# Causal multi-query attention block with modulated norms and top-2 expert mixture

A Trainium2 kernel in raw Bass, and a series of changes to it. Each change is traced through the code, then its result is given.

The kernel walks 8 tiles of 128 tokens, and each tile has 16 steps, one per head pair and batch, partly inside hardware loops. The tensor engine computes scores into `S`, transposes the probabilities through `bankA` and `bankB`, and uses `o_ps` for attention output, next-tile queries and expert products. The scalar engine takes exponentials and copies turned probabilities to `PT`; the vector engine takes row minima, copies the rest, scales outputs and adds expert products into `y`; gpsimd adds most residuals and forms most row factors. Side stages such as norms, keys, router and bias run at fixed steps, with a tail for the last two tiles. Everything is ordered by counting semaphores, among them `fullA`/`freeA`, `fullB`/`freeB`, `o_full`/`o_free`, `y_added` and `summed`.

## The inputs

The reference program's inputs, by name, type and shape:

~~~text
L0_attn_x: float32 [2, 1024, 128]
L0_attn_Wq: float32 [128, 1024]
L0_attn_Wkv: float32 [128, 128]
L0_attn_Wo: float32 [1024, 128]
L0_ffn_gate_w: float32 [8, 128]
L0_ffn_expert_w: float32 [8, 128, 128]
L0_ffn_expert_b: float32 [8, 128]
L0_c: float32 [2, 128]
L0_wmod: float32 [128, 768]
~~~

## The kernel

This version passes the check below. Parts that the changes do not touch are left out, as marked.

~~~python
import numpy as np
import concourse.bass as bass
from concourse import mybir
from contextlib import ExitStack
B, N, DIM = 2, 1024, 128
HEADS, DH = 16, 64
HALF = DH // 2
EXPERTS, TOPK = 8, 2
T = 128
TILES = N // T
PAIRS = HEADS // 2
STEPS = PAIRS * B
TOTAL = TILES * STEPS
BANK = 512
SCALE = float(DH) ** -0.5
EPS = 1e-5
MASKED = 3.0e38
SA, CA, GA, SB, CB, GB = range(6)
LOOPS = ((2, 8), (10, 14))
def blocks(j):
    return j + 1
def uses(j):
    return 1 if blocks(j) <= 4 else 2
def first_part(j):
    return blocks(j) if uses(j) == 1 else min(blocks(j) - 2, 4)
ACT_ALONE = 1
def stages(j, step):
    table = {
        0: [("kv", j + 1)],
        1: [("wo", j - 1), ("comb_T", j - 2)],
        9: [("norm2_T", j - 1), ("k_T", j + 1)],
        14: [("norm1_T", j + 2), ("router", j - 1)],
        15: [("bias", j - 2)],
    }
    if j == 0:
        table[0] = [("kv", 1), ("q_second", 0)]
    return [(name, t) for name, t in table.get(step, []) if 0 <= t < TILES]
HEAD = [("norm1_T", 0), ("kv", 0), ("q_first", 0), ("k_T", 0), ("norm1_T", 1)]
TAIL = [("comb_T", TILES - 2), ("bias", TILES - 2), ("norm2_T", TILES - 1), ("router", TILES - 1),
        ("comb_T", TILES - 1), ("bias", TILES - 1)]
FILLS = {"norm1_T": (0, 1), "kv": (0, 1), "q_first": (1, 1), "q_second": (1, 1), "k_T": (1, 0),
# ... lines 42 to 46 left out
    def stage(name, t):
        nonlocal a, b
        at_stage[name, t] = (a, b)
        a, b = a + FILLS[name][0], b + FILLS[name][1]
# ... lines 51 to 61 left out
AT_STEP, AT_STAGE = ledger()
RSTD = {(1, 0): 1, (1, 1): 2}
# ... lines 64 to 68 left out
RSTD[2, TILES - 1] = len(RSTD) + 1
def added(t, n):
    return n + (t * (STEPS + B) + B)
def summed_before(t, expert, b):
    return ((t - (TILES - 2)) * EXPERTS + expert) * B + b
def bank_counts(j, step):
    if isinstance(step, tuple):
        step, first = step
        a, b = AT_STEP[j, first]
        return (step - first) * uses(j) + a, (step - first) * uses(j) + b
    return AT_STEP[j, step]
# ... lines 80 to 85 left out
def score_chunks(j):
    width = blocks(j) * T
    if width % BANK == T and width > BANK:
        return T, [(0, BANK - T), (BANK - T, width)]
    return 0, [(c, min(c + BANK, width)) for c in range(0, width, BANK)]
def build(nc, x, wq, wkv, wo, gate, expert_w, expert_b, c_t, wmod,
          cos_q, sin_q, cos_k, sin_k, ident, mask, out):
    f32, f32r, bf16, u32 = mybir.dt.float32, mybir.dt.float32r, mybir.dt.bfloat16, mybir.dt.uint32
    ALU, ACT, AX = mybir.AluOpType, mybir.ActivationFunctionType, mybir.AxisListType
    ctx = ExitStack()
    with ctx:
        def sb(name, shape, dt=f32):
            return ctx.enter_context(nc.sbuf_tensor(name, shape, dt))
        def bank(name, shape):
            return ctx.enter_context(nc.psum_tensor(name, shape, f32))
        def sem(name):
            return ctx.enter_context(nc.semaphore(name))
# ... lines 103 to 151 left out
        P = [sb(f"P{i}", [T, N]) for i in range(2)]
        PT = [[sb(f"PT{i}{h}", [T, N]) for h in range(2)] for i in range(2)]
# ... lines 154 to 175 left out
        S = [bank(f"S{h}", [T, N]) for h in range(2)]
# ... lines 177 to 180 left out
        o_out, o_query, o_expert, o_recip = (o_ps[:, i * T:(i + 1) * T] for i in range(4))
        def last_bank(t, half, b):
            if t == TILES - 1:
                return S[b][:, half * BANK:(half + 1) * BANK]
            return (S[half][:, BANK:2 * BANK], (o_ps, q_ps)[half][:])[b]
        def halves_swapped(columns):
            (pitch, parts), (_, n) = columns.ap
            return bass.AP(tensor=columns.tensor, offset=columns.offset + HALF,
                           ap=[[pitch, parts], [DH, n // DH], [-HALF, 2], [1, HALF]])
# ... lines 190 to 215 left out
        least_ready = [sem("least_even"), sem("least_odd")]
        probs = [sem("probs_even"), sem("probs_odd")]
        o_full = sem("o_full")
        o_free = sem("o_free")
        recips_ready = sem("recips_ready")
        rows_ready = sem("rows_ready")
        cols_ready = sem("cols_ready")
        wo_last = sem("wo_last")
        attn_last = sem("attn_last")
        x1_last = sem("x1_last")
        products = sem("products")
        summed = sem("summed")
        finishing = sem("finishing")
        out_last = sem("out_last")
        x1_ready = sem("x1_ready")
        sorted_ready = sem("sorted_ready")
        router_exp = sem("router_exp")
        comb_ready = sem("comb_ready")
        y_added = sem("y_added")
        y_ready = sem("y_ready")
        out_ready = sem("out_ready")
        stored = sem("stored")
        dve_link, pool_link = sem("dve_link"), sem("pool_link")
        block = ctx.enter_context(nc.Block())
        @block.sync
        def _(sp):
            x_v = x.rearrange("b (j p) d -> p b j d", p=T)
            for b in range(B):
                sp.dma_start(x_sb[:, b, 0:2, :], x_v[:, b, 0:2, :]).then_inc(loaded["x0"], 16)
            sp.dma_start(ident_sb[:], ident).then_inc(loaded["consts"], 16)
            sp.dma_start(wkv_sb[:], wkv).then_inc(loaded["w"], 16)
            tables = [(dst, src.rearrange("(j p) d -> p j d", p=T)) for dst, src in
                      ((cosk_sb, cos_k), (sink_sb, sin_k), (cosq_sb, cos_q), (sinq_sb, sin_q))]
            for dst, src in tables:
                sp.dma_start(dst[:, 0:1, :], src[:, 0:1, :]).then_inc(loaded["tables0"], 16)
            sp.dma_start(wq_sb[:], wq).then_inc(loaded["w"], 16)
            sp.dma_start(mask_sb[:], mask).then_inc(loaded["mask"], 16)
            for dst, src in tables:
                sp.dma_start(dst[:, 1:TILES, :], src[:, 1:TILES, :]).then_inc(loaded["tables"], 16)
            for b in range(B):
                sp.dma_start(x_sb[:, b, 2:TILES, :], x_v[:, b, 2:TILES, :]).then_inc(loaded["x1"], 16)
            sp.dma_start(wo_sb[:], wo.rearrange("(h p) d -> p h d", p=2 * DH)).then_inc(loaded["late"], 16)
            sp.dma_start(we_sb[:], expert_w).then_inc(loaded["late"], 16)
            sp.dma_start(gate_sb[:], gate).then_inc(loaded["late"], 16)
            sp.dma_start(eb_sb[:], expert_b).then_inc(loaded["late"], 16)
            def feed(j, hp, b, s):
                if not (isinstance(s, int) and s < 2):
                    sp.wait_ge(q_turned, s - 1)
                sp.dma_start(q_feed[b][:].bitcast(f32).rearrange("p h d -> p (h d)"),
                             q_split[:, j % 2, b].bitcast(f32).rearrange("p n h s d -> p (n h s d)")
                             [:, bass.ds(hp * 4 * DH, 4 * DH)]).then_inc(q_fed[b], 16)
            def store(t):
                for b in range(B):
                    if t == TILES - 1:
                        sp.wait_ge(out_last, b + 1)
                    else:
                        sp.wait_ge(out_ready, B * t + b + 1)
                    sp.dma_start(out[b, t * T:(t + 1) * T, :], (y_last if t == TILES - 1 else out_sb)[b][:]).then_inc(stored, 16)
            for j in range(TILES):
                if j >= 1:
                    sp.wait_ge(q_ready, (j - 1) * STEPS + 2)
                for b in range(B):
                    if j == 0:
                        sp.wait_ge(wide_ready, b + 1)
                    feed(j, 0, b, j * STEPS + b)
                if j >= 1:
                    sp.wait_ge(q_ready, (j - 1) * STEPS + PAIRS)
                with sp.Fori(1, PAIRS // 2) as hp:
                    for b in range(B):
                        feed(j, hp, b, hp * 2 + (j * STEPS + b))
                if j == 0:
                    sp.wait_ge(wide_ready, 4)
                else:
                    sp.wait_ge(q_ready, j * STEPS)
                with sp.Fori(PAIRS // 2, PAIRS) as hp:
                    for b in range(B):
                        feed(j, hp, b, hp * 2 + (j * STEPS + b))
                if j >= 3:
                    store(j - 3)
            for t in range(TILES - 3, TILES):
                store(t)
            sp.wait_ge(stored, 16 * B * TILES)
        @block.tensor
        def _(pe):
            def fill(free, count):
                if not (isinstance(count, int) and count < 1):
                    pe.wait_ge(free, count)
# ... lines 303 to 318 left out
                                     start=True, stop=False)
                    nc.tensor.matmul(S[h][:, at + c0:at + c1], qT[b][:, h, :], k_stack[:, 1, b, c0:c1],
                                     start=False, stop=(c1 < width))
                nc.tensor.matmul(S[h][:, at + width - T:at + width], ident_bf[:], mask_bf[:],
                                 start=False, stop=True).then_inc(scores[h], 1)
            def turn_probs(j, s, step, h):
                a, b = bank_counts(j, step)
                pe.wait_ge(probs[h], s + 1)
                nb = blocks(j)
                if uses(j) == 1:
                    chunks = [((bankA, bankB)[h], (fullA, fullB)[h], (freeA, freeB)[h], (a, b)[h], 0, nb)]
                else:
                    chunks = [(bankA, fullA, freeA, a + h, 0, first_part(j)),
                              (bankB, fullB, freeB, b + h, first_part(j), nb)]
                for bank_, full, free, count, k0, k1 in chunks:
                    fill(free, count)
                    for k in range(k0, k1):
                        last = nc.tensor.transpose(bank_[:, (k - k0) * T:(k - k0 + 1) * T],
                                                   P[h][:, k * T:(k + 1) * T], ident_sb[:])
                    last.then_inc(full, 1)
            def product_read(j, step):
                if isinstance(step, int) and step == 0:
                    if j >= 3:
                        pe.wait_ge(y_added, added(j - 3, STEPS))
                elif j >= 2:
                    pe.wait_ge(y_added, step + added(j - 2, 0))
            def side_work(j, s, step, hp, b, last_in_bank):
                if not (isinstance(s, int) and s < 1):
# ... lines 347 to 351 left out
                if j + 1 < TILES:
                    ins = nc.tensor.matmul(o_query, h1T[:, (j + 1) % 2, b, :], wq_sb[:, bass.ds(hp * 2 * DH, 2 * DH)],
                                           start=True, stop=True)
                    if last_in_bank:
                        ins.then_inc(o_full, 1)
                if j >= 2:
                    nc.tensor.matmul(o_expert, h2T[:, j % 2, b, :], we_sb[:, bass.ds(hp * DIM, DIM)],
                                     start=True, stop=True)
            def pv(j, s, step, b):
                pe.wait_ge(rows_ready, s + 1)
                nc.tensor.transpose(o_recip, recip_rows[b][:].rearrange("p h d -> p (h d)"), ident_sb[:])
                a_count, b_count = bank_counts(j, step)
                pe.wait_ge(freeA, a_count + uses(j))
                pe.wait_ge(freeB, b_count + uses(j))
                nb = blocks(j)
                for k in range(nb):
                    for h in range(2):
                        last = nc.tensor.matmul(o_out[h * DH:(h + 1) * DH, :], v_sb[:, b, k, :],
                                                PT[b][h][:, k * T:(k + 1) * T],
                                                start=(k == 0), stop=(k == nb - 1))
                last.then_inc(o_full, 1)
            def stage(name, t):
                a, b = AT_STAGE[name, t]
                if name == "norm1_T":
                    pe.wait_ge(normed1_ready, t + 1)
                    fill(freeB, b)
                    for i in range(B):
                        last = nc.tensor.transpose(bankB[:, i * T:(i + 1) * T], normed1[:, i, :], ident_sb[:])
                    last.then_inc(fullB, 1)
                elif name == "kv":
                    pe.wait_ge(freeB, AT_STAGE["norm1_T", t][1] + 1)
# ... lines 383 to 437 left out
            def last_products(t, half, b):
                if t == TILES - 1 and half == 1:
                    pe.wait_ge(summed, summed_before(t - 1, 4 * b + 3, 0) + 1)
                nc.tensor.matmul(last_bank(t, half, b), h2T[:, t % 2, b, :], we_sb[:, half * BANK:(half + 1) * BANK],
                                 start=True, stop=True).then_inc(products, 1)
            def last_projection(b, first, end):
                pe.wait_ge(o_free, TOTAL - 2)
                for hp in range(first, end):
                    last = nc.tensor.matmul(S[b][:, 0:DIM], oT[(TILES - 1) % 2][:, b, hp, :], wo_sb[:, hp, :],
                                            start=(hp == 0), stop=(hp == PAIRS - 1))
                if end == PAIRS:
                    last.then_inc(wo_last, 1)
            def one_step(j, step, at, hp, b, prev, nxt):
                s = step + j * STEPS
                if not (isinstance(s, int) and s + 2 >= TOTAL):
                    queries(s + 2, b)
                for h in range(2):
                    if nxt is not None:
                        qk(nxt, s + 1, 1 - b, h)
                    turn_probs(j, s, at, h)
                    if h == 0 and isinstance(s, int) and s == TOTAL - 1:
                        last_projection(0, 0, PAIRS - 1)
                side_work(j, s, step, hp, b, prev is None)
                if prev is not None:
                    pv(prev[0], s - 1, prev[1], 1 - b)
            pe.wait_ge(silu_ready, 1)
            for n, m in enumerate((SA, CA, SB, CB)):
                last = nc.tensor.matmul(bankA[:, n * B:(n + 1) * B], wmod_sb[:, m * DIM:(m + 1) * DIM],
                                        silu[:, 2, :], start=True, stop=True)
            last.then_inc(fullA, 1)
            pe.wait_ge(loaded["consts"], 16)
            pe.wait_ge(loaded["w"], 32)
# ... lines 470 to 480 left out
            ka, kb = AT_STAGE["k_T", 0]
            pe.wait_ge(freeA, ka + 1)
            pe.wait_ge(masks_ready, 1)
            qk(0, 0, 0, 0)
# ... lines 485 to 487 left out
            for j in range(TILES):
                for step in plan(j):
# ... lines 490 to 492 left out
                                at = hp * 2 + b
                                one_step(j, at, (at, step[0]), hp, b, (j, (at - 1, step[0])), j)
                        continue
                    prev = (j, step - 1) if step else ((j - 1, STEPS - 1) if j else None)
                    nxt = j if step < STEPS - 1 else (j + 1 if j + 1 < TILES else None)
                    if step == STEPS - 1 and nxt is not None:
                        pe.wait_ge(freeA, AT_STAGE["k_T", nxt][0] + 1)
                    one_step(j, step, step, step // 2, step % 2, prev, nxt)
                    if step == 0 and j == 1:
                        pe.wait_ge(loaded["late"], 64)
                    for name, t in stages(j, step):
                        stage(name, t)
            last_projection(1, 0, 3)
            pe.wait_ge(o_free, TOTAL - 1)
            last_projection(0, PAIRS - 1, PAIRS)
            pe.wait_ge(y_added, added(TILES - 3, STEPS))
            pv(TILES - 1, TOTAL - 1, STEPS - 1, 1)
            stage(*TAIL[0])
            last_projection(1, 3, PAIRS - 1)
            pe.wait_ge(o_free, TOTAL)
            last_projection(1, PAIRS - 1, PAIRS)
            stage(*TAIL[1])
            for b in range(B):
                last_products(TILES - 2, 0, b)
            last_products(TILES - 2, 1, 0)
            stage(*TAIL[2])
            last_products(TILES - 2, 1, 1)
            stage(*TAIL[3])
            pe.wait_ge(attn_last, B)
            for b in range(B):
                last_products(TILES - 1, 0, b)
            last_products(TILES - 1, 1, 0)
            stage(*TAIL[4])
            last_products(TILES - 1, 1, 1)
            stage(*TAIL[5])
        @block.scalar
        def _(act):
            act.dma_start(c_sb[:], c_t).then_inc(loaded["mod"], 16)
            act.dma_start(wmod_sb[:], wmod).then_inc(loaded["mod"], 16)
            def turn_queries(s, b):
                act.wait_ge(q_turned, s + 1)
                nc.scalar.copy(qT[b][:].rearrange("p h t -> p (h t)"), q_ps[:, 0:2 * T]).then_inc(qT_ready, 1)
            def keep_probs(j, s, at, b, h):
                a, bc = bank_counts(j, at)
                if uses(j) == 1 and h == 1:
                    if j < ACT_ALONE:
                        act.wait_ge(fullB, bc + 1)
                        if not (isinstance(s, int) and s < 2):
                            act.wait_ge(o_full, s)
                        nc.scalar.copy(PT[b][h][:, 0:blocks(j) * T], bankB[:, 0:blocks(j) * T]).then_inc(freeB, 1)
                    return
                cols = first_part(j) * T
                act.wait_ge(fullA, a + (h + 1))
                if not (isinstance(s, int) and s < 2):
                    act.wait_ge(o_full, s)
                nc.scalar.copy(PT[b][h][:, 0:cols], bankA[:, 0:cols]).then_inc(freeA, 1)
            def exponential(j, s, b, h, turned):
                act.wait_ge(least_ready[h], s + 1)
                if turned is not None:
                    act.wait_ge(*turned)
                width, at = blocks(j) * T, score_chunks(j)[0]
                nc.scalar.activation(P[h][:, 0:width], S[h][:, at:at + width], ACT.Exp,
                                     bias=least[:, h:h + 1], scale=-1.0,
                                     accum_out=sums[b][:, h:h + 1]).then_inc(probs[h], 1)
            def one_step(j, step, at, b, nxt):
                s = step + j * STEPS
                if not (isinstance(s, int) and s + 2 >= TOTAL):
                    turn_queries(s + 2, b)
                a, bb = bank_counts(j, at)
                for h in range(2):
                    keep_probs(j, s, at, b, h)
                    if nxt is not None:
                        if uses(j) == 1:
                            turned = ((fullA, a + 1), (fullB, bb + 1))[h]
                        else:
                            turned = (fullB, bb + (h + 1))
                        if not (isinstance(s, int) and s < 1):
                            act.wait_ge(recips_ready, s)
                        exponential(nxt, s + 1, 1 - b, h, turned)
            def stage(name, t):
                a, b = AT_STAGE[name, t]
                if name == "norm1_T":
                    act.wait_ge(fullB, b + 1)
                    if t == 0:
                        act.wait_ge(freeA, 1)
                    for i in range(B):
                        last = nc.scalar.activation(h1T[:, t % 2, i, :], bankB[:, i * T:(i + 1) * T], ACT.Identity,
                                                    bias=mod_cols[:, 0, i:i + 1], scale=mod_cols[:, 1, i:i + 1])
                    last.then_inc(freeB, 1)
                elif name == "norm2_T":
                    act.wait_ge(fullB, b + 1)
                    for i in range(B):
                        last = nc.scalar.activation(h2T[:, t % 2, i, :], bankB[:, i * T:(i + 1) * T], ACT.Identity,
                                                    bias=mod_cols[:, 2, i:i + 1], scale=mod_cols[:, 3, i:i + 1])
                    last.then_inc(freeB, 1)
                elif name == "q_first":
                    wide_highs(0)
                elif name == "router":
                    act.wait_ge(sorted_ready, t + 1)
                    for i in range(B):
                        last = nc.scalar.activation(e_sorted[:, i, :], sorted_l[:, i, :], ACT.Exp,
                                                    bias=neg_top[:, i:i + 1], accum_out=e_sum[:, i:i + 1])
                    last.then_inc(router_exp, 1)
                elif name == "k_T":
                    act.wait_ge(fullA, a + 1)
                    nc.scalar.copy(k_stack[:, :, :, t * T:(t + 1) * T],
                                   bankA[:].rearrange("p (s b t) -> p s b t", s=2, b=B)).then_inc(freeA, 1)
            def wide_highs(c):
                for i in range(B):
                    act.wait_ge(wide_sum, 2 * c + i + 1)
                    nc.scalar.copy(q_split[:, 0, i, 4 * c:4 * c + 4, :, 0, :].rearrange("p n h d -> p (n h) d"),
                                   wide_cos[:, i]).then_inc(wide_high, 1)
            act.wait_ge(halves_ready, 1)
            nc.scalar.activation(warm[:], minus_half[:], ACT.Exp)
            act.wait_ge(loaded["mod"], 32)
            nc.scalar.activation(silu[:, 0, :], c_sb[:], ACT.Exp, scale=-1.0).then_inc(silu_exp, 1)
            act.wait_ge(loaded["consts"], 16)
            nc.scalar.copy(ident_bf[:], ident_sb[:])
            nc.scalar.copy(ident_r[:], ident_sb[:])
            for name, t in HEAD[:-1]:
                stage(name, t)
                if name == "kv":
                    act.wait_ge(loaded["mask"], 16)
                    nc.scalar.copy(mask_bf[:], mask_sb[:]).then_inc(masks_ready, 1)
            turn_queries(0, 0)
            turn_queries(1, 1)
# ... lines 619 to 637 left out
        def _(dve):
            links = [0]
            def link(ins):
                links[0] += 1
                ins.then_inc(dve_link, 1)
                dve.wait_ge(dve_link, links[0])
            def smallest(j, s, h):
                dve.wait_ge(scores[h], s + 1)
                width, at = blocks(j) * T, score_chunks(j)[0]
                nc.vector.tensor_reduce(least[:, h:h + 1], S[h][:, at:at + width], AX.X, ALU.min)\
                    .then_inc(least_ready[h], 1)
            def keep_probs(j, s, at, b, h):
                _, bc = bank_counts(j, at)
                if (uses(j) == 1 and h == 0) or j < ACT_ALONE:
                    return
                first = 0 if uses(j) == 1 else first_part(j)
                cols = (blocks(j) - first) * T
                dve.wait_ge(fullB, bc + 1 if uses(j) == 1 else bc + (h + 1))
                if not (isinstance(s, int) and s < 2):
                    dve.wait_ge(o_full, s)
                nc.vector.tensor_copy(PT[b][h][:, first * T:first * T + cols], bankB[:, 0:cols]).then_inc(freeB, 1)
            def reciprocals(j, s, b):
                dve.wait_ge(probs[1], s + 1)
                if not (isinstance(s, int) and s < 2):
                    dve.wait_ge(rows_ready, s - 1)
                nc.vector.reciprocal(recips[b][:], sums[b][:]).then_inc(recips_ready, 1)
                if j == 0:
                    dve.wait_ge(recips_ready, s + 1)
                    nc.vector.tensor_copy(recip_rows[b][:], recips[b][:].unsqueeze(2).to_broadcast([T, 2, DH]))\
                        .then_inc(rows_ready, 1)
            def expert(j, step, hp, b):
                dve.wait_ge(y_added, step + (added(j - 2, 0) - 1))
                nc.vector.scalar_tensor_tensor(out=y[b][:], in0=o_expert, scalar=comb[j % 2][:, b, bass.ds(hp, 1)],
                                               in1=y[b][:], op0=ALU.mult, op1=ALU.add).then_inc(y_added, 1)
            def later(j):
                return uses(j) == 2
            def one_step(j, step, at, hp, b, nxt, prev, prev_hp, before):
                s = step + j * STEPS
                for h in range(2):
                    if nxt is not None:
                        smallest(nxt, s + 1, h)
                    keep_probs(j, s, at, b, h)
                    if h == 0 and before is not None:
                        expert(*before)
                reciprocals(j, s, b)
                outputs(j, step, s, hp, b, prev, prev_hp)
            def outputs(j, step, s, hp, b, prev, prev_hp):
                dve.wait_ge(o_full, s + 1)
                if prev is not None:
                    nc.vector.tensor_copy(recip_cols[:], o_recip).then_inc(cols_ready, 1)
# ... lines 688 to 692 left out
                if prev is not None:
                    dve.wait_ge(cols_ready, s)
                    nc.vector.tensor_tensor(oT[prev % 2][:, 1 - b].rearrange("p h t -> p (h t)")
                                            [:, bass.ds(prev_hp * T, T)],
                                            o_out, recip_cols[:], ALU.mult).then_inc(o_free, 1)
                if 2 <= j < TILES and not later(j) and not (isinstance(step, int) and step == 0):
                    expert(j, step, hp, b)
# ... lines 700 to 711 left out
            def norm1_stats(t):
                if t < TILES:
                    norm_stats(x_sb[:, :, t, :], stats, mean_var)
            def norm1(t):
                if t < TILES:
                    dve.wait_ge(rstd_ready, RSTD[1, t])
                    if t >= 1:
                        dve.wait_ge(fullB, AT_STAGE["norm1_T", t - 1][1] + 1)
                    normalise(x_sb[:, :, t, :], normed1, mean_var, rstd, normed1_ready)
            def norm2_stats(t):
                dve.wait_ge(x1_ready, t + 1)
                norm_stats(x_sb[:, :, t, :], stats2, mean_var2)
            def norm2(t):
                dve.wait_ge(rstd_ready, RSTD[2, t])
                normalise(x_sb[:, :, t, :], normed2, mean_var2, rstd2, normed2_ready)
# ... lines 727 to 732 left out
            def wide_low(c, i):
                dve.wait_ge(wide_high, 2 * c + i + 1)
                heads = q_split[:, 0, i, 4 * c:4 * c + 4]
                nc.vector.tensor_tensor(heads[:, :, :, 1, :].rearrange("p n h d -> p (n h) d"), wide_cos[:, i],
                                        heads[:, :, :, 0, :].rearrange("p n h d -> p (n h) d").bitcast(f32),
                                        ALU.subtract).then_inc(wide_ready, 1)
            def stage(name, t):
                a, b = AT_STAGE[name, t]
                if name == "kv":
                    dve.wait_ge(fullB, b + 1)
                    kv = bankB[:, 0:B * 2 * DH].rearrange("p (b d) -> p b d", b=B)
                    nc.vector.tensor_copy(v_sb[:, :, t, :], kv[:, :, DH:2 * DH])
                    if t >= 1:
                        dve.wait_ge(k_ready, t)
                    for i in range(B):
                        last = rope(bankB[:, i * 2 * DH:i * 2 * DH + DH], k_cos[:, i:i + 1], k_sin[:, i:i + 1],
                                    cosk_sb[:, t, :], sink_sb[:, t, :], 1)
                    last.then_inc(freeB, 1)
                elif name in ("q_first", "q_second"):
                    c = int(name == "q_second")
                    for i, (bank_, full, free, count) in enumerate(((bankA, fullA, freeA, a), (bankB, fullB, freeB, b))):
                        dve.wait_ge(full, count + 1)
                        if c == 1:
                            dve.wait_ge(wide_ready, i + 1)
                        rope(bank_[:], wide_cos[:, i], wide_sin[:, i], cosq_sb[:, 0, :], sinq_sb[:, 0, :], 8)\
                            .then_inc(free, 1)
                    if c == 0:
                        for i in range(B):
                            wide_low(0, i)
                elif name == "wo":
                    dve.wait_ge(fullA, a + 1)
                    nc.vector.tensor_tensor(attn[:], bankA[:, 0:B * DIM].rearrange("p (b d) -> p b d", b=B),
                                            gates[:, 0], ALU.mult).then_inc(freeA, 1)
                elif name == "router":
                    dve.wait_ge(fullA, a + 1)
                    nc.vector.tensor_copy(logits[:], bankA[:, 0:B * EXPERTS].rearrange("p (b e) -> p b e", b=B))\
                        .then_inc(freeA, 1)
                    dve.wait_ge(freeA, a + 1)
                    for i in range(B):
                        last = nc.vector.max(sorted_l[:, i, :], logits[:, i, :])
                    link(last)
                    nc.vector.tensor_scalar(neg_top[:], sorted_l[:, :, 0], -1.0, None, ALU.mult).then_inc(sorted_ready, 1)
                    for i in range(B):
                        last = nc.vector.max_index(top_idx[:, i, :], sorted_l[:, i, :], logits[:, i, :])
                    link(last)
                    link(nc.vector.tensor_copy(top_idx_f[:], top_idx[:]))
                elif name == "comb_T":
                    dve.wait_ge(fullB, b + 1)
                    nc.vector.tensor_copy(combT[:], bankB[0:EXPERTS, 0:B * T].rearrange("p (b t) -> p b t", b=B))\
                        .then_inc(freeB, 1)
                elif name == "bias":
                    dve.wait_ge(fullA, a + 1)
                    if t < TILES - 2:
                        dve.wait_ge(y_added, added(t, STEPS - (1 if later(t + 2) and t + 2 < TILES - 1 else 0)))
                        for i in range(B):
                            last = nc.vector.tensor_tensor(y[i][:], y[i][:], bankA[:, i * DIM:(i + 1) * DIM], ALU.add)
                    else:
                        for i in range(B):
                            last = nc.vector.tensor_copy(y[i][:], bankA[:, i * DIM:(i + 1) * DIM])
                    last.then_inc(freeA, 1)
                    dve.wait_ge(freeA, a + 1)
            def sum_products(t, first, end):
                for e in range(first, end):
                    for i in range(B):
                        n = summed_before(t, e, i)
                        if e % 4 == 0:
                            dve.wait_ge(products, (t - (TILES - 2)) * 4 + e // 4 * B + i + 1)
                        to = (y if t == TILES - 2 else y_last)[i]
                        column = last_bank(t, e // 4, i)[:, e % 4 * DIM:(e % 4 + 1) * DIM]
                        weight = comb[t % 2][:, i, e:e + 1]
                        if t == TILES - 1 and e == 0:
                            ins = nc.vector.tensor_scalar(to[:], column, weight, None, ALU.mult)
                        else:
                            if n >= B:
                                dve.wait_ge(summed, n - 1)
                            ins = nc.vector.scalar_tensor_tensor(out=to[:], in0=column, scalar=weight, in1=to[:],
                                                                 op0=ALU.mult, op1=ALU.add)
                        ins.then_inc(summed, 1)
            def gate_y(t, i):
                if t >= 1:
                    dve.wait_ge(out_ready, B * (t - 1) + i + 1)
                nc.vector.tensor_tensor(y_gated[i][:], y[i][:], gates[:, 1, i, :], ALU.mult).then_inc(y_ready, 1)
            def top_weights(t):
                dve.wait_ge(router_exp, t + 1)
                link(nc.vector.reciprocal(e_rec[:], e_sum[:]))
                link(nc.vector.tensor_tensor(top_w[:], e_sorted[:, :, 0:TOPK],
                                             e_rec[:].unsqueeze(2).to_broadcast([T, B, TOPK]), ALU.mult))
                for i in range(B):
                    for k in range(TOPK):
                        last = nc.vector.tensor_scalar(comb_k[:, i, k, :], iota_sb[:], top_idx_f[:, i, k:k + 1],
                                                       top_w[:, i, k:k + 1], ALU.is_equal, ALU.mult)
                link(last)
            def combine_weights(t):
                if t >= 2:
                    dve.wait_ge(y_ready, B * (t - 1))
                    dve.wait_ge(fullB, AT_STAGE["comb_T", t - 2][1] + 1)
                nc.vector.tensor_tensor(comb[t % 2][:], comb_k[:, :, 0, :], comb_k[:, :, 1, :], ALU.add).then_inc(comb_ready, 1)
                dve.wait_ge(comb_ready, t + 1)
            dve.wait_ge(loaded["x0"], 16 * B)
# ... lines 832 to 853 left out
            def s_last(j, step):
                return j * STEPS + step == TOTAL - 1
# ... lines 856 to 867 left out
            for j in range(TILES):
                for step in plan(j):
# ... lines 870 to 890 left out
                    if step == 0 and j >= 3:
                        dve.wait_ge(y_added, added(j - 3, STEPS))
                        for i in range(B):
                            gate_y(j - 3, i)
                    if step == 0 and j >= 2:
                        combine_weights(j - 2)
                        for i in range(B):
                            nc.vector.memset(y[i][:], 0.0).then_inc(y_added, 1)
                        if not later(j):
                            expert(j, 0, 0, 0)
                    if step in (8, 14, 15) and j == 0:
                        gate_rows((8, 14, 15).index(step))
                    if step == 0 and j == 0:
                        dve.wait_ge(loaded["x1"], 16 * B)
                        dve.wait_ge(consts_ready, 1)
                    if step == 8 and j >= 1:
                        norm2(j - 1)
                    if step == 9:
                        norm1(j + 2)
                    if s_last(j, step):
                        expert(j, step, PAIRS - 1, 1)
                    if step:
                        for name, t in stages(j, step):
                            stage(name, t)
                    if step == 1:
                        norm1_stats(j + 2)
                    if step == 1 and j == 0:
                        for i in range(B):
                            wide_low(1, i)
                    if step == STEPS - 1 and 1 <= j < TILES - 1:
                        top_weights(j - 1)
            dve.wait_ge(y_added, added(TILES - 3, STEPS))
            for i in range(B):
                gate_y(TILES - 3, i)
            def last_attention(i):
                tile_ = x_sb[:, i, TILES - 1, :]
                dve.wait_ge(wo_last, i + 1)
                nc.vector.tensor_tensor(attn[:, i, :], S[i][:, 0:DIM], gates[:, 0, i, :], ALU.mult)\
                    .then_inc(attn_last, 1)
                dve.wait_ge(attn_last, i + 1)
                nc.vector.tensor_tensor(tile_, tile_, attn[:, i, :], ALU.add).then_inc(x1_last, 1)
                dve.wait_ge(x1_last, i + 1)
                link(nc.vector.bn_stats(stats2[:, i, :], tile_))
                ins = nc.vector.bn_aggr(mean_var2[:, i, :], stats2[:, i, :])
# ... lines 935 to 942 left out
            last_attention(1)
            stage(*TAIL[1])
            norm2(TILES - 1)
            sum_products(TILES - 2, 0, 4)
            stage(*TAIL[3])
            sum_products(TILES - 2, 4, 6)
            top_weights(TILES - 1)
            combine_weights(TILES - 1)
            sum_products(TILES - 2, 6, EXPERTS)
            dve.wait_ge(summed, summed_before(TILES - 1, 0, 0))
            for i in range(B):
                gate_y(TILES - 2, i)
            sum_products(TILES - 1, 0, 4)
            stage(*TAIL[4])
            sum_products(TILES - 1, 4, EXPERTS)
            dve.wait_ge(summed, summed_before(TILES, 0, 0))
            dve.wait_ge(fullA, AT_STAGE["bias", TILES - 1][0] + 1)
            for i in range(B):
                nc.vector.tensor_tensor(y_last[i][:], y_last[i][:], bankA[:, i * DIM:(i + 1) * DIM], ALU.add)\
                    .then_inc(finishing, 1)
            for i in range(B):
                dve.wait_ge(finishing, i + 1)
                nc.vector.tensor_tensor(y_last[i][:], y_last[i][:], gates[:, 1, i, :], ALU.mult).then_inc(finishing, 1)
            for i in range(B):
                dve.wait_ge(finishing, B + i + 1)
                nc.vector.tensor_tensor(y_last[i][:], y_last[i][:], x_sb[:, i, TILES - 1, :], ALU.add)\
                    .then_inc(out_last, 1)
        @block.gpsimd
        def _(pool):
            links = [0]
            def link(ins):
                links[0] += 1
                ins.then_inc(pool_link, 1)
                pool.wait_ge(pool_link, links[0])
            def inverse_deviation(count, mean_var_, var_eps_, rstd_):
                pool.wait_ge(stats_ready, count)
                link(nc.gpsimd.tensor_scalar(var_eps_[:], mean_var_[:, :, 1], EPS, None, ALU.add))
                nc.gpsimd.tensor_tensor(rstd_[:], var_eps_[:], minus_half[:], ALU.pow).then_inc(rstd_ready, 1)
            def keys(t):
                pool.wait_ge(freeB, AT_STAGE["kv", t][1] + 1)
                if t >= 1:
                    pool.wait_ge(fullA, AT_STAGE["k_T", t - 1][0] + 1)
                link(nc.gpsimd.tensor_tensor(k_cos[:], k_cos[:], k_sin[:], ALU.add))
                nc.gpsimd.tensor_copy(k_split[:, :, 2, :], k_cos[:])
# ... lines 987 to 989 left out
            def wide_queries(c):
                for i in range(B):
                    a, b = AT_STAGE[("q_first", "q_second")[c], 0]
                    pool.wait_ge((freeA, freeB)[i], (a, b)[i] + 1)
                    nc.gpsimd.tensor_tensor(wide_cos[:, i], wide_cos[:, i], wide_sin[:, i], ALU.add).then_inc(wide_sum, 1)
            def query_pair(j, step, hp, b):
                n = step + (j * STEPS + 1)
                pool.wait_ge(rope_parts, n)
                nc.gpsimd.tensor_tensor(rope_cos[:, b], rope_cos[:, b], rope_sin[:, b], ALU.add).then_inc(rope_sum, 1)
                pair = q_split[:, (j + 1) % 2, b, bass.ds(hp, 1)]
                pool.wait_ge(rope_sum, n)
# ... lines 1001 to 1004 left out
            def rows(s, b):
                pool.wait_ge(recips_ready, s + 1)
                if not (isinstance(s, int) and s < 2):
                    pool.wait_ge(o_full, s)
                nc.gpsimd.tensor_tensor(recip_rows[b][:], recips[b][:].unsqueeze(2).to_broadcast([T, 2, DH]),
                                        ones[:], ALU.mult).then_inc(rows_ready, 1)
            def residual(t):
                pool.wait_ge(freeA, AT_STAGE["wo", t][0] + 1)
                nc.gpsimd.tensor_tensor(x_sb[:, :, t, :], x_sb[:, :, t, :], attn[:], ALU.add).then_inc(x1_ready, 1)
            def result(t, i):
                pool.wait_ge(y_ready, B * t + i + 1)
                if t >= 1:
                    pool.wait_ge(stored, 16 * B * t)
                nc.gpsimd.tensor_tensor(out_sb[i][:], y_gated[i][:], x_sb[:, i, t, :], ALU.add).then_inc(out_ready, 1)
# ... lines 1019 to 1068 left out
def kernel(L0_attn_x, L0_attn_Wq, L0_attn_Wkv, L0_attn_Wo, L0_ffn_gate_w, L0_ffn_expert_w, L0_ffn_expert_b,
# ... lines 1070 to 1085 left out
    aps = [nc.dram_tensor(f"{k}_dram", v.shape, mybir.dt.from_np(v.dtype), kind="ExternalInput").ap()
           for k, v in arrays.items()]
    out = nc.dram_tensor("out_dram", (B, N, DIM), mybir.dt.float32, kind="ExternalOutput").ap()
# ... lines 1089 to 1092 left out
~~~

## The check

Each version is built for the chip and then run in the instruction-level simulator with its race detector on. The run must end, and the outputs must be finite and agree with the reference within bounds. A version can fail by a data race (a PSUM bank conflict among them), a semaphore race, a deadlock, NaN or inf, wrong values, a read of memory that it has not written, or a refusal by the build. The simulator fills memory that was never written with NaN and refuses most reads of bytes that still belong to an earlier tile.

## Change 1, to the kernel above

~~~diff
--- before.py
+++ after.py
@@ -952,21 +952,15 @@
             dve.wait_ge(summed, summed_before(TILES - 1, 0, 0))
             for i in range(B):
                 gate_y(TILES - 2, i)
-            sum_products(TILES - 1, 0, 4)
             stage(*TAIL[4])
-            sum_products(TILES - 1, 4, EXPERTS)
+            sum_products(TILES - 1, 0, EXPERTS)
             dve.wait_ge(summed, summed_before(TILES, 0, 0))
             dve.wait_ge(fullA, AT_STAGE["bias", TILES - 1][0] + 1)
             for i in range(B):
-                nc.vector.tensor_tensor(y_last[i][:], y_last[i][:], bankA[:, i * DIM:(i + 1) * DIM], ALU.add)\
-                    .then_inc(finishing, 1)
-            for i in range(B):
-                dve.wait_ge(finishing, i + 1)
-                nc.vector.tensor_tensor(y_last[i][:], y_last[i][:], gates[:, 1, i, :], ALU.mult).then_inc(finishing, 1)
-            for i in range(B):
-                dve.wait_ge(finishing, B + i + 1)
-                nc.vector.tensor_tensor(y_last[i][:], y_last[i][:], x_sb[:, i, TILES - 1, :], ALU.add)\
-                    .then_inc(out_last, 1)
+                last = nc.vector.tensor_tensor(y_last[i][:], y_last[i][:], bankA[:, i * DIM:(i + 1) * DIM], ALU.add)
+                link(last)
+                link(nc.vector.tensor_tensor(y_last[i][:], y_last[i][:], gates[:, 1, i, :], ALU.mult))
+                nc.vector.tensor_tensor(y_last[i][:], y_last[i][:], x_sb[:, i, TILES - 1, :], ALU.add).then_inc(out_last, 1)
         @block.gpsimd
         def _(pool):
             links = [0]
~~~

In the tail, the vector engine now takes the last tile's comb_T stage before all of that tile's sum_products, and finishes y_last[i] one batch at a time through link instead of finishing. Two things are to be checked: whether the tensor engine can signal fullB for that comb_T without any sum now placed behind it, and whether each write of y_last[i] completes before the next instruction reads it.

The tensor engine reaches `stage(*TAIL[4])` after `pe.wait_ge(attn_last, B)` and three `last_products` calls for tile 7. The one with half 1 awaits `summed_before(t - 1, 4 * b + 3, 0) + 1`, which is 7 for b = 0: a sum of tile 6. The vector engine issues all 16 sums of tile 6 and `combine_weights(TILES - 1)` ahead of its comb_T, and `last_attention(1)` has already waited for `attn_last` 2. The later `last_products(TILES - 1, 1, 1)` awaits 15, again a tile 6 sum. The sums of tile 7 need `products` 5 to 8, and none of those calls waits for a tile 7 sum. No circle exists.

`dve.wait_ge(summed, summed_before(TILES, 0, 0))` asks for 32, so every sum into `y_last` has completed. For each batch, `link` raises `dve_link` and waits for the new total, first after the `bankA` addition and again after the gate product. The last addition raises `out_last`, batch 0 before batch 1, which matches the store's wait for `b + 1`.

Verdict: it passes the check.

Result: the version passed the check.

## Change 2, to the kernel above

~~~diff
--- before.py
+++ after.py
@@ -22,8 +22,8 @@
 def uses(j):
     return 1 if blocks(j) <= 4 else 2
 def first_part(j):
-    return blocks(j) if uses(j) == 1 else min(blocks(j) - 2, 4)
-ACT_ALONE = 1
+    return blocks(j) if uses(j) == 1 else (blocks(j) + 1) // 2
+ACT_ALONE = 2
 def stages(j, step):
     table = {
         0: [("kv", j + 1)],
@@ -669,6 +669,7 @@
                 dve.wait_ge(y_added, step + (added(j - 2, 0) - 1))
                 nc.vector.scalar_tensor_tensor(out=y[b][:], in0=o_expert, scalar=comb[j % 2][:, b, bass.ds(hp, 1)],
                                                in1=y[b][:], op0=ALU.mult, op1=ALU.add).then_inc(y_added, 1)
+                dve.wait_ge(y_added, step + added(j - 2, 0))
             def later(j):
                 return uses(j) == 2
             def one_step(j, step, at, hp, b, nxt, prev, prev_hp, before):
~~~

first_part now splits the longer tiles in half, rounded up, ACT_ALONE becomes 2, and expert waits on y_added after its own instruction. Two things are to be checked: whether turn_probs and both keep_probs functions agree on each bank's blocks and on the one engine that raises freeB, and whether the count awaited at the end of expert is always reached by increments already issued.

`turn_probs` splits at `first_part(j)`, now 3, 3, 4, 4 for tiles 4 to 7, so `bankB` receives 2, 3, 3, 4 blocks; four blocks are 512 columns, one bank. The scalar engine copies `first_part(j) * T` columns of `bankA`, and the vector engine copies `blocks(j) - first` blocks of `bankB` to `PT` from the same `first`. In tiles 0 and 1 the h = 1 turn in `bankB` is copied by the scalar engine, while the vector engine returns on `j < ACT_ALONE`. In tiles 2 and 3 the roles are reversed. Each `bankB` turn raises `freeB` once. At tile 1 the scalar copy waits for `fullB`, and for `o_full` at s, which covers `pv` of step s - 2, the last reader of that `PT`.

`expert` opens by waiting for `step + (added(j - 2, 0) - 1)`, and its instruction then adds 1. The closing wait asks for `step + added(j - 2, 0)`, exactly that sum. It needs no later instruction and no other engine, so it always ends.

Verdict: it passes the check.

Result: the version passed the check.

## Change 3, on top of change 1

~~~diff
--- before.py
+++ after.py
@@ -919,6 +919,7 @@
                             wide_low(1, i)
                     if step == STEPS - 1 and 1 <= j < TILES - 1:
                         top_weights(j - 1)
+            expert(TILES - 1, STEPS - 1, PAIRS - 1, 1)
             dve.wait_ge(y_added, added(TILES - 3, STEPS))
             for i in range(B):
                 gate_y(TILES - 3, i)
~~~

A call expert(TILES - 1, STEPS - 1, PAIRS - 1, 1) is added on the vector engine after the tile loop, ahead of the wait before gate_y. Two things are to be checked: whether the product of that step enters y[1] exactly once over the loop and the tail, and whether the y_added count awaited before gate_y covers every write of y[1] issued until then.

`s_last(j, step)` is true at tile 7, step 15, since 112 + 15 = 127, and there the loop already calls `expert(j, step, PAIRS - 1, 1)`. The added line has the same four arguments. The product in `o_expert` therefore enters `y[1]` twice.

Six tiles of 2 memsets and 16 additions bring `y_added` to 108 with the loop's call. The tensor engine's tail waits for `added(TILES - 3, STEPS)`, which is 90 + 16 + 2 = 108, and then runs `pv`, whose first instruction after a wait on `rows_ready` transposes into `o_recip`. The added call waits only for 15 + 91 = 106, already met, and reads `o_expert`. Both are slices of `o_ps`, one bank, on all partitions, and no semaphore orders the read against the transpose. The Trainium skill's page "PSUM — Partial Sum Buffer" says that this collides even on different columns.

The vector engine's own wait for 108 also leaves the 109th increment uncovered, so `gate_y` may read `y[1]` too early. That read stands behind the extra `expert`, so the `o_ps` conflict is met first.

Verdict: it fails with a data race.

Result: the version failed with a data race.

~~~text
PsumBankConflict: PSUM bank conflict (core 0): DVE READ(o_ps) and the earlier PE WRITE(o_ps) both use PSUM bank 6, partitions 0-31, and nothing orders them: the earlier instruction is PE instruction #4155 and engine DVE is only synchronized with PE instructions through #4150. Two engines may not access one 2048-byte PSUM bank within the same 32-partition quadrant at the same time, reads included and whether or not their bytes overlap (here partitions 0-127 on PE and 0-127 on DVE): the bank is one single-ported RAM per partition and the hardware does not arbitrate. On trn2 the NEFF runs to completion and NRT reports TRAINIUM_NC_ERROR_TYPE_PSUM_COLLISION (NRT_EXEC_COMPLETED_WITH_ERR, code 1004), a colliding read can return corrupted data and a colliding Activation or DVE write is mostly dropped; measured for every pairing of a PE write, an Activation read or write and a DVE read or write in one block, clean across quadrants and across banks. Order the two with a semaphore wait, or put them on different banks. (neuron-cc's scheduler fences such pairs, in a pass concourse does not run; Tile serializes the accesses to each PSUM bank.)
[cut]
~~~
